# A change to a kernel

A Trainium2 kernel in raw Bass. Each change is traced through the code before it is run; then its result is given, and at the end why.

## The inputs

From the reference program:

~~~python
kernel_name = 'mk_seq_preln_d1_jaxref_r8_0c9815'
~~~

The reference program's inputs, by name, type and shape:

~~~text
L0_attn_x: float32 [1, 2048, 256]
L0_attn_Wq: float32 [256, 256]
L0_attn_Wk: float32 [64, 256]
L0_attn_Wv: float32 [64, 256]
L0_attn_Wp: float32 [256, 256]
L0_ffn_gate_w: float32 [16, 256]
L0_ffn_w_gate_up: float32 [16, 256, 352]
L0_ffn_w_down: float32 [16, 176, 256]
L0_ffn_shared_gate_up: float32 [256, 704]
L0_ffn_shared_down: float32 [352, 256]
~~~

## The kernel

This version passes the check below. Parts that the changes do not touch are left out, as marked.

~~~python
import math
from contextlib import ExitStack
import concourse.bass as bass
from concourse import mybir
F32 = mybir.dt.float32
BF16 = mybir.dt.bfloat16
I32 = mybir.dt.int32
U32 = mybir.dt.uint32
ALU = mybir.AluOpType
ACT = mybir.ActivationFunctionType
AX = mybir.AxisListType
P = 128
T, C = 2048, 256
NT = T // P
HQ, HK, D = 16, 4, 16
GH = HQ // HK
HALF = D // 2
QKV = (HQ + 2 * HK) * D
KC = C // P
NCH, CT, CW = 4, 4, 512
NP_ = 6
KROW = NP_ * D
MROW = 3
SROW = KROW + MROW
# ... lines 25 to 38 left out
CHUNKS = [0, 2, 3, 1]
# ... lines 40 to 44 left out
UNITS = [(c, g) for c in CHUNKS for g in range(HK)]
def key_blocks(c):
    return CT * (c + 1)
STEPS = [(u, j) for u, (c, g) in enumerate(UNITS) for j in range(key_blocks(c))]
PIECES = [(u, hh, r, k) for u, (c, g) in enumerate(UNITS) for r in range(CT) for hh in range(GH)
          for k in range(c + 1)]
STEPS_TO = [sum(1 for s in STEPS if s[0] <= u) for u in range(len(UNITS))]
PIECES_TO = [sum(1 for a in PIECES if a[0] <= u) for u in range(len(UNITS))]
DIAG = [m for m, (u, j) in enumerate(STEPS) if j >= CT * UNITS[u][0]]
def attention_order():
# ... lines 55 to 58 left out
    length = [1.0 - max(0, j - CT * UNITS[u][0]) / CT for u, j in STEPS]
    start = [sum(length[:m]) for m in range(len(STEPS))]
    work = [0.15 + (1.0 if k < UNITS[u][0] else (r + 1) / CT) for u, hh, r, k in PIECES]
# ... lines 62 to 64 left out
    first = [start[STEPS_TO[u] - key_blocks(c)] for u, (c, g) in enumerate(UNITS)]
    taken = 0
    def take_piece(now):
# ... lines 68 to 71 left out
        if taken == PIECES_TO[u]:
            order.append(("split", u))
            later.append((now + TO_SHIFT, ("shift", u, 0)))
            later.append((now + TO_SHIFT + APART, ("shift", u, 1)))
    def take_maxima(now, ahead, unit):
        nonlocal taken
        left = [(done_to[PIECES_TO[v]] - done_to[taken]) / max(first[v] - AHEAD - now, 1e-3)
                for v in range(unit + 1, len(UNITS)) if PIECES_TO[v] > taken]
# ... lines 80 to 84 left out
    def take(u, now):
        order.append(("take", u))
        later.append((now + 1.0, ("turn", u)))
        if u % HK == HK - 1:
            n = u // HK
            for k in range(4):
                later.append((now + 2.0 + k, (("turn_out", "project")[k // 2], n, k % 2)))
            for k, e in enumerate((("stats", n), ("root", n), ("norm", n), ("apply", n), ("turn_x", n, 0),
                                   ("turn_x", n, 1), ("logits", n), ("rank", n))):
# ... lines 94 to 100 left out
    for c in range(PREP, NCH):
        for f in range(NFILL):
# ... lines 103 to 105 left out
            while quota > 0 and taken < PIECES_TO[DEEP - 1]:
# ... lines 107 to 110 left out
    while taken < PIECES_TO[0]:
        take_piece(now)
    take_later(now, ("shift", 0))
    order.append(("score", 0, 0))
    order.append(("score", 0, 1))
    for m, (u, j) in enumerate(STEPS):
        more = m + 1 < len(STEPS)
        q = length[m] / 4
        take_later(start[m], ("shift", STEPS[m + 1][0]) if more and STEPS[m + 1][1] == 0 else ())
# ... lines 120 to 125 left out
        if more:
            order.append(("score", m + 1, 1))
        take_maxima(start[m] + 2 * q, q, u)
        if m:
            order.append(("values", m - 1, 1))
        take_maxima(start[m] + 3 * q, q, u)
        if m in STEPS_TO:
            take(u - 1, start[m])
    n = LAST
    order += [("up", 0), ("values", m, 0), ("values", m, 1), ("take", u), ("up", 1), ("turn", u), ("gate", 0),
              ("turn_out", n, 0), ("turn_out", n, 1), ("up", 2), ("project", n, 0), ("project", n, 1), ("down", 0),
              ("gate", 1), ("stats", n), ("root", n), ("norm", n), ("apply", n), ("up", 3), ("down", 1),
              ("gate", 2), ("turn_x", n, 0), ("turn_x", n, 1), ("up", 4), ("logits", n), ("rank", n), ("routes",),
              ("down", 2), ("gate", 3), ("places",), ("up", 5), ("down", 3), ("gate", 4), ("slot_onehots",),
              ("up", 6), ("pos_onehots",), ("down", 4)]
    return order
DEEP = 5
NFILL = (HQ + HK) // 2
PREP = 2
ORDER = attention_order()
USES = [e for e in ORDER + [("tokens",)] if e[0] in ("max", "shift", "turn", "turn_out", "project", "turn_x",
                                                    "logits", "places", "tokens")]
RBANKS = 3
# ... lines 149 to 155 stand in the diff
            step(t, t % RING, t // RING, lambda d, t=t: t + d < SLOTS)
    loops = (SLOTS - 3) // RING - 1
    straight(0, RING)
    with fori(0, loops) as b:
        for q in range(RING):
            step(RING + q + RING * b, q, 1 + b, lambda d: True)
    straight(RING + RING * loops, SLOTS)
def program(nc, x, wqkv, wp, rope, wgate, wgu, wdn, wsgu, wsdn, out):
    with ExitStack() as ctx:
        def sb(name, shape, dt=F32):
            return ctx.enter_context(nc.sbuf_tensor(name, shape, dt))
        def sem(name):
            return ctx.enter_context(nc.semaphore(name))
        ps = ctx.enter_context(nc.psum_tensor("ps", [P, 8, 512], F32))
        SCB, OB = 3, 7
        x_sb = sb("x_sb", [P, NT, C])
        xn = sb("xn", [P, NT, C])
        wp_sb = sb("wp_sb", [P, KC, C])
        rope_sb = sb("rope_sb", [P, NT, 3, HALF])
        big = sb("big", [P, (HQ + HK) * T], BF16)
        Qs = big[:, 0:HQ * T].rearrange("p (h t) -> p h t", h=HQ)
        Ks = big[:, HQ * T:].rearrange("p (h t) -> p h t", h=HK)
        bigf = big[:, :].bitcast(F32)
# ... lines 179 to 189 left out
        Qn = [piece(HQ * PARTW // 2).bitcast(BF16).rearrange("p (h n) -> p h n", h=HQ), Qs[:, :, T - CW:T - CW + PARTW]]
        Kn = [piece(HK * PARTW // 2).bitcast(BF16).rearrange("p (h n) -> p h n", h=HK), Ks[:, :, T - CW:T - CW + PARTW]]
# ... lines 192 to 195 left out
        V = sb("V", [P, NT, HK, VC])
# ... lines 197 to 206 left out
        probs = sb("probs", [P, PSLOT, GH, CW])
        scratch = probs[:, :, :, :].rearrange("p s h t -> p (s h t)")
        RQ = CT * (HQ + HK) * D
# ... lines 210 to 214 left out
        maskq = sb("maskq", [P, 2 * CW - P])
        junk = sb("junk", [P, 2, CW])
        part = sb("part", [P, DEEP, GH, CT, NCH])
        neg = sb("neg", [P, DEEP, GH, CT])
        nd1 = sb("nd1", [P, DEEP, GH, CT])
        nd2 = sb("nd2", [P, DEEP, GH, CT])
        M3 = sb("M3", [P, DEEP, GH, CT, 4], BF16)
        OT = sb("OT", [P, CW])
        rden = sb("rden", [P, CT, GH])
# ... lines 224 to 258 left out
        before = sb("before", [P, P], BF16)
# ... lines 260 to 290 left out
        ln_step = sem("ln_step")
        ln_step2 = sem("ln_step2")
        std_done = sem("std_done")
        xn_ready = sem("xn_ready")
        xnT_ps = sem("xnT_ps")
        xnT_ready = sem("xnT_ready")
        qkv_ps = sem("qkv_ps")
        v_ready = sem("v_ready")
        rope_step = sem("rope_step")
        qpart = sem("qpart")
        kpart = sem("kpart")
        split_step = sem("split_step")
        k_step = sem("k_step")
        stack_ready = sem("stack_ready")
        stack_ps = sem("stack_ps")
        stack_even = sem("stack_even")
        stack_odd = sem("stack_odd")
        neg_ready = sem("neg_ready")
        neg_step = sem("neg_step")
        m3_ready = sem("m3_ready")
        s_ready = sem("s_ready")
        exp_done = sem("exp_done")
        masked = sem("masked")
        pv_done = sem("pv_done")
# ... lines 315 to 320 stand in the diff
        expert_w = sem("expert_w")
        stats2 = sem("stats2")
        var2_ready = sem("var2_ready")
        std2_done = sem("std2_done")
        ln2_step = sem("ln2_step")
        xn2_ready = sem("xn2_ready")
        route = sem("route")
        lexp_done = sem("lexp_done")
        hots_ready = sem("hots_ready")
        slots_ready = sem("slots_ready")
        dest_ready = sem("dest_ready")
        xg_in = [sem(f"xg_in{q}") for q in range(RING)]
        xt_ready = sem("xt_ready")
        xt_taken = sem("xt_taken")
        gu_ready = sem("gu_ready")
        silu_done = sem("silu_done")
        h_ready = sem("h_ready")
        th_ready = sem("th_ready")
        ht_taken = sem("ht_taken")
        ht_full = sem("ht_full")
        dn_ready = sem("dn_ready")
        y_taken = sem("y_taken")
        tok_ready = sem("tok_ready")
        onehots = sem("onehots")
        xd_out = sem("xd_out")
        places_step = sem("places_step")
        y_out = [sem(f"y_out{q}") for q in range(RING)]
        yg_in = [sem(f"yg_in{q}") for q in range(YG)]
        mixed = sem("mixed")
        out_done = sem("out_done")
        block = ctx.enter_context(nc.Block())
        x_v = x.rearrange("(i p) c -> p i c", p=P)
        out_v = out.rearrange("(i p) c -> p i c", p=P)
        xd_v = xd.rearrange("(i p) c -> p i c", p=P)
        RANKS = 2 * CT + 3
# ... lines 356 to 361 stand in the diff
                sp.dma_start(x_sb[:, CT * c:CT * c + CT, :], x_v[:, CT * c:CT * c + CT, :]).then_inc(x_in[c], 16)
                if c == 0:
                    sp.dma_start(wqkv_sb[:, :, :], wqkv).then_inc(w_in, 16)
                    sp.dma_start(rope_sb[:, :, :, :], rope).then_inc(w_in, 16)
            sp.dma_start(wp_sb[:, :, :], wp).then_inc(w_in, 16)
            sp.dma_start(wgate_sb[:, :, :], wgate).then_inc(ffn_w, 16)
            sp.dma_start(wsgu_sb[:, :, :], wsgu).then_inc(ffn_w, 16)
            sp.dma_start(wsdn_sb[:, 0:SH - 1, :], wsdn[0:(SH - 1) * P, :].rearrange("(k p) n -> p k n", p=P)).then_inc(ffn_w, 16)
            sp.dma_start(wsdn_sb[0:SREST, SH - 1, :], wsdn[(SH - 1) * P:, :]).then_inc(ffn_w, 16)
            sp.wait_ge(s_ready, 2 * len(STEPS))
            sp.dma_start(wgu_sb, wgu).then_inc(expert_w, 16)
            sp.dma_start(wdn_sb, wdn).then_inc(expert_w, 16)
            def slot_out(t, q, turn, live):
                sp.wait_ge(y_taken, EARLY + t + 1)
                sp.dma_start(ys[bass.ds(t * P, P), :], yb[:, q, :]).then_inc(y_out[q], 16)
            ring_loop(sp.Fori, slot_out)
            for i in range(0, NT, 2):
                sp.wait_ge(mixed, TOPK * (i + 2))
                j = TILES[i]
                sp.dma_start(out_v[:, j:j + 2, :], x_sb[:, j:j + 2, :]).then_inc(out_done, 16)
            sp.wait_ge(out_done, 16 * NT // 2)
        @block.gpsimd
        def _(pool):
# ... lines 385 to 393 left out
            pool.affine_select(out=maskq[:, CW - P:CW], in_=maskq[:, CW - P:CW], compare_op=ALU.is_ge, fill=NEG,
# ... lines 395 to 412 left out
            for e in ORDER:
                if e[0] == "split":
                    u, b = e[1], e[1] % DEEP
                    pool.wait_ge(neg_ready, u + 1)
                    if u >= DEEP:
                        pool.wait_ge(ring_ready, 1 + USE["shift", u - DEEP, 1])
# ... lines 419 to 427 left out
                elif e[0] == "values" and e[2] == 0 and e[1] in DIAG:
                    m = e[1]
                    u, j = STEPS[m]
                    lo = P * (j - CT * UNITS[u][0])
                    pool.wait_ge(exp_done, 2 * m + 2)
                    pr = probs[:, m % PSLOT, :, lo:lo + P]
                    pool.affine_select(out=pr, in_=pr, compare_op=ALU.is_ge, fill=0.0, base=0,
                                       pattern=[[0, GH], [1, P]], channel_multiplier=-1).then_inc(masked, 1)
# ... lines 436 to 453 left out
        def _(act):
# ... lines 455 to 457 left out
            def take_xnT(c):
                for h in range(2):
# ... lines 460 to 462 left out
                    act.activation(xnT[:, 2 * h:2 * h + 2, :, :],
                                   ps[:, h, :].rearrange("p (i k t) -> p i k t", i=2, k=KC), ACT.Copy).then_inc(xnT_ready, 1)
            def values(c):
# ... lines 466 to 468 left out
                act.activation(V[:, CT * c:CT * c + CT, :, 0:D],
                               ps[:, 2:6, (HQ + HK) * D:QKV].rearrange("p i (g d) -> p i g d", g=HK),
                               ACT.Copy).then_inc(v_ready, 1)
            def first_part(c, i):
# ... lines 473 to 476 left out
                act.activation(part_of(Qn, c, i, slice(0, 3)), src[:, i, 0:HQ, :].unsqueeze(2).to_broadcast([P, HQ, 3, D]),
                               ACT.Copy).then_inc(qpart, 1)
                act.activation(part_of(Kn, c, i, slice(0, 6, 3)), src[:, i, HQ:, :].unsqueeze(2).to_broadcast([P, HK, 2, D]),
                               ACT.Copy).then_inc(kpart, 1)
                act.activation(part_of(Kn, c, i, slice(5, 6)), src[:, i, HQ:, :].unsqueeze(2), ACT.Copy).then_inc(kpart, 1)
            def second_parts(c):
                act.wait_ge(split_step, 2 * CT * c + CT)
                for i in range(CT):
                    act.activation(part_of(Qn, c, i, slice(3, 5)), res[:, i, 0:HQ, :].unsqueeze(2).to_broadcast([P, HQ, 2, D]),
                                   ACT.Copy).then_inc(qpart, 1)
                    act.activation(part_of(Kn, c, i, slice(1, 6, 3))[:, :, 0:2], res[:, i, HQ:, :].unsqueeze(2).to_broadcast([P, HK, 2, D]),
                                   ACT.Copy).then_inc(kpart, 1)
            def take_stack(c, f):
                act.wait_ge(stack_ps, NFILL * c + f + 1)
                dst = Qs[0:KROW, 2 * f:2 * f + 2] if f < HQ // 2 else Ks[0:KROW, 2 * f - HQ:2 * f - HQ + 2]
                act.activation(dst[:, :, CW * c:CW * c + CW],
                               ps[0:KROW, 7, :].bitcast(BF16).rearrange("p (h t) -> p h t", h=2),
                               ACT.Copy).then_inc(stack_odd, 1)
# ... lines 495 to 513 left out
                    second_parts(c + 1)
                take_stack(c, f)
                if c + 1 < NCH and f in (1, 3):
                    first_part(c + 1, 1 + f // 2)
                if c + 1 < NCH and f == 3:
                    first_part(c + 1, 3)
            for c in range(PREP):
                for f in range(NFILL):
                    stack_step(c, f)
            def silu(n, b, w):
                act.wait_ge(gu_ready, n + 1)
                if not isinstance(n, int) or n >= 2:
                    act.wait_ge(h_ready, n - 1)
                act.activation(gate_act[:, b, 0:w], ps[:, GB + b, 0:w], ACT.Silu).then_inc(silu_done, 1)
            def take_hidden(n, b, shared=False):
                act.wait_ge(th_ready, n + 1)
                if not isinstance(n, int) or n >= 2:
                    act.wait_ge(dn_ready, n - 1)
                if shared:
                    full = (SH - 1) * P
                    act.activation(hT[:, b, 0:full], ps[:, TB, 0:full], ACT.Copy).then_inc(ht_full, 1)
                    act.activation(hT[0:SREST, b, full:full + P], ps[0:SREST, TB, full:full + P], ACT.Copy).then_inc(ht_taken, 1)
                else:
                    act.activation(hT[0:IH, b, 0:2 * P], ps[0:IH, TB, 0:2 * P], ACT.Copy).then_inc(ht_taken, 1)
# ... lines 538 to 543 stand in the diff
                    take_hidden(e[1], e[1] % 2, True)
                elif e[0] == "take":
                    u = e[1]
                    act.wait_ge(pv_done, STEPS_TO[u])
                    if u:
                        act.wait_ge(ring_ready, 1 + USE["turn", u - 1])
                    act.activation(OT[:, :], ps[:, OB, :], ACT.Copy).then_inc(o_copied, 1)
                elif e[0] == "root":
                    n, c = e[1], CHUNKS[e[1]]
                    act.wait_ge(var2_ready, n + 1)
                    act.activation(std[:, CT * c:CT * c + CT], var[:, CT * c:CT * c + CT], ACT.Sqrt).then_inc(std2_done, 1)
                elif e[0] == "apply":
                    n, c = e[1], CHUNKS[e[1]]
                    act.wait_ge(ln2_step, 6 * n + 6)
                    for i in range(CT * c, CT * c + CT):
                        act.activation(xn[:, i, :], x_sb[:, i, :], ACT.Identity, bias=nmr[:, i:i + 1],
                                       scale=rstd[:, i:i + 1]).then_inc(xn2_ready, 1)
                elif e[0] == "logits":
                    n, c = e[1], CHUNKS[e[1]]
                    act.wait_ge(xn2_ready, CT * (n + 1))
                    act.dma_start(xd_v[:, CT * c:CT * c + CT, :], xn[:, CT * c:CT * c + CT, :]).then_inc(xd_out, 16)
                if e[0] != "score":
                    continue
                _, m, h = e
                u, j = STEPS[m]
                lo = max(0, P * (j - CT * UNITS[u][0]))
# ... lines 570 to 572 left out
                act.activation(probs[:, m % PSLOT, 2 * h:2 * h + 2, lo:CW],
                               ps[:, SCB + 2 * h:SCB + 2 * h + 2, lo:CW], ACT.Exp, scale=SCALE).then_inc(exp_done, 1)
# ... lines 575 to 580 left out
            def routed(t, q, turn, live):
# ... lines 582 to 589 left out
        def _(dve):
# ... lines 591 to 619 left out
            def rotate(c, steps=range(5)):
                s = 5 * c
                dst = qk[c % 2]
                src = ps[:, 2:6, 0:(HQ + HK) * D].rearrange("p i (h d) -> p i h d", d=D)
                shape = [P, CT, HQ + HK, HALF]
# ... lines 625 to 660 left out
            def take_stack(c, f):
                dve.wait_ge(stack_ps, NFILL * c + f + 1)
                dst = Qs[0:KROW, 2 * f:2 * f + 2] if f < HQ // 2 else Ks[0:KROW, 2 * f - HQ:2 * f - HQ + 2]
                dve.tensor_copy(dst[:, :, CW * c:CW * c + CW],
                                ps[0:KROW, 6, :].bitcast(BF16).rearrange("p (h t) -> p h t", h=2)).then_inc(stack_even, 1)
# ... lines 666 to 670 left out
            dve.memset(Ks[KROW:P, :, 0:T - CW], 1.0).then_inc(ones_set, 1)
# ... lines 672 to 705 left out
            def places():
                bank = ps[:, BANK["places",], :]
                dve.wait_ge(ring_ready, USE["places",] + 1)
                dve.tensor_scalar(cnt_i[:, :], bank[:, NT * E:(NT + 1) * E], P - 1.0, None, ALU.add).then_inc(places_step, 1)
# ... lines 710 to 724 left out
                dve.tensor_tensor(where[:, :, :], bank[:, 0:NT * E].rearrange("p (i e) -> p i e", i=NT),
# ... lines 726 to 730 left out
                dve.nop().then_inc(ring_used, 1)
# ... lines 732 to 762 left out
            def tokens():
                bank = ps[:, BANK["tokens",], :]
                dve.wait_ge(ring_ready, USE["tokens",] + 1)
                dve.tensor_copy(tok_p[:, :], bank[:, 0:SLOTS]).then_inc(places_step, 1)
                dve.wait_ge(places_step, 21)
                dve.tensor_tensor(tok_i[:, :], tok_p[:, :], bank[:, SLOTS:2 * SLOTS], ALU.add).then_inc(tok_ready, 1)
                dve.wait_ge(tok_ready, 1)
                dve.nop().then_inc(ring_used, 1)
            def weights():
                dve.wait_ge(lexp_done, 1)
                dve.tensor_reduce(lsum[:, :], lexp[:, :, 0:E], AX.X, ALU.add).then_inc(places_step, 1)
                dve.wait_ge(places_step, 22)
                dve.reciprocal(wtok[:, 0, :], lsum[:, :]).then_inc(places_step, 1)
                dve.wait_ge(places_step, 23)
                dve.tensor_tensor(wtok[:, 1, :], wtok[:, 0, :], lexp[:, :, E], ALU.mult).then_inc(places_step, 1)
            def gate(n, b, up):
                w = up.shape[1]
                dve.wait_ge(silu_done, n + 1)
                if not isinstance(n, int) or n >= 2:
                    dve.wait_ge(th_ready, n - 1)
                dve.tensor_tensor(hidden[:, b, 0:w], gate_act[:, b, 0:w], up, ALU.mult).then_inc(h_ready, 1)
            def shared_gate(n):
                gate(n, n % 2, ps[:, UB + n % 2, 0:SI])
            def routed_gate(n, b):
                gate(n, b, ps[:, GB + b, I:2 * I])
            def take_slot(s, b):
                dve.wait_ge(xt_ready, s + 1)
                if not isinstance(s, int) or s >= 2:
                    dve.wait_ge(gu_ready, EARLY + s - 1)
                dve.tensor_copy(xgT[:, b, :], ps[:, XB + b, 0:KC * P]).then_inc(xt_taken, 1)
            def add_shared(n):
                i = TILES[n] if n < EARLY else TILES[n - SLOTS]
# ... lines 795 to 801 stand in the diff
                    stack_step(e[1], e[2])
                elif e[0] == "gate":
                    shared_gate(e[1])
                elif e[0] == "down":
                    add_shared(e[1])
                elif e[0] == "routes":
                    routes()
                elif e[0] == "places":
                    places()
                elif e[0] == "slot_onehots":
                    slot_onehots()
                elif e[0] == "pos_onehots":
                    pos_onehots()
                elif e[0] == "ones":
                    dve.wait_ge(stack_odd, NCH * NFILL // 2)
                    dve.wait_ge(stack_even, NCH * NFILL // 2)
                    dve.memset(Ks[KROW:P, :, T - CW:T], 1.0).then_inc(ones_set, 1)
                elif e[0] == "max":
                    n = e[1]
                    u, hh, r, k = PIECES[n]
                    c = UNITS[u][0]
                    w = CW if k < c else P * (r + 1)
                    src = bank[:, 0:w]
                    if k < c:
# ... lines 826 to 832 stand in the diff
                    u = e[1]
                    c = UNITS[u][0]
                    dve.wait_ge(ring_used, USE["max", PIECES_TO[u] - 1] + 1)
                    if u >= DEEP:
# ... lines 837 to 855 stand in the diff
                        dve.wait_ge(ring_ready, 1 + USE["turn_out", u // HK - 1, 1])
                    dve.tensor_tensor(
                        attn[:, :, GH * D * g:GH * D * (g + 1)].rearrange("p i (h d) -> p i h d", h=GH), o[:, :, :, 0:D],
                        rden[:, :, :].unsqueeze(3).to_broadcast([P, CT, GH, D]), ALU.mult).then_inc(ring_used, 1)
                elif e[0] == "turn_out":
                    _, n, h = e
                    if n:
                        dve.wait_ge(ring_ready, 1 + USE["project", n - 1, h])
                    dve.tensor_copy(aT[:, 2 * h:2 * h + 2, :, :], bank.rearrange("p (i k t) -> p i k t", i=2, k=KC)
                                    ).then_inc(ring_used, 1)
                elif e[0] == "project":
                    _, n, h = e
                    c = CHUNKS[n]
                    xt = x_sb[:, CT * c + 2 * h:CT * c + 2 * h + 2, :]
                    dve.wait_ge(xn_ready, NT)
                    dve.tensor_tensor(xt, bank.rearrange("p (i n) -> p i n", i=2), xt, ALU.add
                                      ).then_inc(x2_done, 1)
                    dve.wait_ge(x2_done, 2 * n + h + 1)
                    dve.nop().then_inc(ring_used, 1)
                elif e[0] == "stats":
                    n, c = e[1], CHUNKS[e[1]]
                    dve.wait_ge(x2_done, 2 * n + 2)
                    for i in range(CT * c, CT * c + CT):
                        dve.bn_stats(stats[:, i, :], x_sb[:, i, :]).then_inc(stats2, 1)
                    for i in range(CT):
                        dve.wait_ge(stats2, 2 * CT * n + i + 1)
                        dve.bn_aggr(mv[:, CT * c + i, :], stats[:, CT * c + i, :]).then_inc(stats2, 1)
                    dve.wait_ge(stats2, 2 * CT * (n + 1))
                    dve.tensor_scalar(var[:, CT * c:CT * c + CT], mv[:, CT * c:CT * c + CT, 1], EPS, None,
                                      ALU.add).then_inc(var2_ready, 1)
                elif e[0] == "norm":
                    n, c = e[1], CHUNKS[e[1]]
                    newton(slice(CT * c, CT * c + CT), std2_done, n + 1, ln2_step, 6 * n)
                    dve.wait_ge(ln2_step, 6 * n + 5)
                    dve.scalar_tensor_tensor(out=nmr[:, CT * c:CT * c + CT], in0=mv[:, CT * c:CT * c + CT, 0], scalar=-1.0,
                                             in1=rstd[:, CT * c:CT * c + CT], op0=ALU.mult, op1=ALU.mult
                                             ).then_inc(ln2_step, 1)
                elif e[0] == "turn_x":
                    _, n, h = e
                    i = CT * CHUNKS[n] + 2 * h
                    dve.tensor_copy(xT_all[:, i:i + 2, :, :], bank.rearrange("p (i k t) -> p i k t", i=2, k=KC)
                                    ).then_inc(ring_used, 1)
                elif e[0] == "logits":
                    c = CHUNKS[e[1]]
                    dve.wait_ge(consts, 17)
                    dve.tensor_copy(lg[:, CT * c:CT * c + CT, :], bank[:, 0:CT * E].rearrange("p (i e) -> p i e", i=CT)
                                    ).then_inc(ring_used, 1)
# ... lines 903 to 909 stand in the diff
                    dve.tensor_tensor(lsub[:, t, 0:E], lg[:, t, :], top[:, t, 0:1].to_broadcast([P, CT, E]),
                                      ALU.subtract).then_inc(route, 1)
                    dve.tensor_tensor(lsub[:, t, E:E + 1], top[:, t, 1:2], top[:, t, 0:1], ALU.subtract).then_inc(route, 1)
                    for i in range(CT * c, CT * c + CT):
                        dve.max_index(top_i[:, i, :], top[:, i, :], lg[:, i, :]).then_inc(route, 1)
                    dve.wait_ge(route, RANKS * n + 2 * CT + 2)
                    dve.tensor_copy(top_f[:, t, :], top_i[:, t, 0:TOPK]).then_inc(route, 1)
            shared_gate(MIXED_IN)
            slot_experts()
            tokens()
            for n in range(MIXED_IN, EARLY):
                if n + 1 < EARLY:
                    shared_gate(n + 1)
                else:
                    routed_gate(n + 1, 0)
                if n >= EARLY - 3:
                    take_slot(n - EARLY + 3, (n - EARLY + 3) % 2)
                add_shared(n)
                if n == EARLY - 3:
                    weights()
            def routed(t, q, turn, live):
                n = EARLY + t
                if live(1):
# ... lines 933 to 938 left out
                if not isinstance(t, int) or t >= RING:
                    dve.wait_ge(y_out[q], 16 * turn)
                dve.tensor_copy(yb[:, q, :], ps[:, DB, 0:C]).then_inc(y_taken, 1)
# ... lines 942 to 957 left out
        def _(pe):
            def turn_x(c):
                for h in range(2):
# ... lines 961 to 963 left out
                    for i in range(2):
                        for k in range(KC):
                            t = pe.transpose(ps[:, h, (2 * i + k) * P:(2 * i + k + 1) * P],
                                             xn[:, CT * c + 2 * h + i, k * P:(k + 1) * P], identf[:, :])
                    t.then_inc(xnT_ps, 1)
            def project_qkv(c, i):
                if i == 0 and c == 0:
                    pe.wait_ge(w_in, 48)
                elif i == 0:
# ... lines 973 to 975 left out
                for k in range(KC):
                    m = pe.matmul(ps[:, 2 + i, 0:QKV], xnT[:, i, k, :], wqkv_sb[:, k, :],
                                  start=(k == 0), stop=(k == KC - 1))
                m.then_inc(qkv_ps, 1)
            def turn_stack(c, f):
# ... lines 981 to 988 left out
                bank = ps[0:KROW, 6 + f % 2, :].bitcast(BF16)
                for h in range(2):
                    for i in range(CT):
                        hh = 2 * f + h
                        src = Qn[c % 2][:, hh, :] if hh < HQ else Kn[c % 2][:, hh - HQ, :]
                        t = pe.transpose(bank[:, (CT * h + i) * P:(CT * h + i + 1) * P],
                                         src[:, i * KROW:(i + 1) * KROW], identb[:, :])
                t.then_inc(stack_ps, 1)
            pe.wait_ge(consts, 8)
            for c in range(2):
                turn_x(c)
                for i in range(CT):
                    project_qkv(c, i)
            def stack_step(c, f):
                if c + 2 < NCH and f == 0:
                    turn_x(c + 2)
                turn_stack(c, f)
                if c + 2 < NCH and 0 < f <= CT:
                    project_qkv(c + 2, f - 1)
            for c in range(PREP):
                for f in range(NFILL):
                    stack_step(c, f)
            def shared_up(n):
                i = TILES[n] if n < EARLY else TILES[n - SLOTS]
                if n >= 2:
                    pe.wait_ge(h_ready, n - 1)
                else:
                    pe.wait_ge(exp_done, 2 * len(STEPS))
                for half in range(2):
                    for k in range(KC):
                        m = pe.matmul(ps[:, (GB, UB)[half] + n % 2, 0:SI], xT_all[:, i, k, :],
                                      wsgu_sb[:, k, half * SI:(half + 1) * SI], start=(k == 0), stop=(k == KC - 1))
# ... lines 1021 to 1027 stand in the diff
                pe.wait_ge(hots_ready, 1)
                pe.wait_ge(consts, 17)
                pe.matmul(bank[:, 0:(NT + 1) * E], before[:, :], hots[:, :, :].rearrange("p i e -> p (i e)"),
                          start=True, stop=False)
                for i in range(NT):
                    t = pe.matmul(bank[:, (i + 1) * E:(NT + 1) * E].rearrange("p (i e) -> p i e", e=E), onesb[:, :],
                                  hots[:, i:i + 1, :].to_broadcast([P, NT - i, E]), start=False, stop=(i == NT - 1))
                t.then_inc(ring_ready, 1)
            def tokens():
                bank = free_bank(("tokens",))
                pe.wait_ge(onehots, 2 + TOPK + TOPK * NT)
                for n in range(TOPK * NT):
                    t = pe.matmul(bank[:, 0:2 * SLOTS], pos_hot[:, n, :], slot_val[:, n, :],
                                  start=(n == 0), stop=(n == TOPK * NT - 1))
                t.then_inc(ring_ready, 1)
            def turn_hidden(n, b, shared=False):
                pe.wait_ge(h_ready, n + 1)
                if not isinstance(n, int) or n >= 1:
                    pe.wait_ge(ht_taken, n)
                for k in range(SH if shared else 2):
                    lo, hi = (k * P, min((k + 1) * P, SI)) if shared else (k * IH, (k + 1) * IH)
                    t = pe.transpose(ps[0:hi - lo, TB, k * P:(k + 1) * P], hidden[:, b, lo:hi], identf[:, :])
                t.then_inc(th_ready, 1)
            def shared_down(n):
# ... lines 1052 to 1055 left out
                for k in range(SH):
                    rows = P if k < SH - 1 else SREST
                    m = pe.matmul(ps[:, DB, 0:C], hT[0:rows, n % 2, k * P:(k + 1) * P], wsdn_sb[0:rows, k, :],
                                  start=(k == 0), stop=(k == SH - 1))
                m.then_inc(dn_ready, 1)
            for e in ORDER:
                if e in USE:
                    bank = free_bank(e)
                if e[0] == "stack":
                    stack_step(e[1], e[2])
                elif e[0] == "max":
# ... lines 1067 to 1070 left out
                        pe.wait_ge(rope_step, 5 * NCH)
                    u, hh, r, k = PIECES[n]
                    c, g = UNITS[u]
                    w = CW if k < c else P * (r + 1)
                    t = (CT * c + r) * P
                    pe.matmul(bank[:, 0:w], Qs[0:KROW, GH * g + hh, t:t + P],
                              Ks[0:KROW, g, CW * k:CW * k + w], start=True, stop=True).then_inc(ring_ready, 1)
                elif e[0] == "shift":
                    _, u, h = e
                    pe.wait_ge(m3_ready, u + 1)
                    rows = bank[KROW:SROW, :].bitcast(BF16)
                    for q in range(2):
                        for r in range(CT):
                            t = pe.transpose(rows[:, (CT * q + r) * P:(CT * q + r + 1) * P],
                                             M3[:, u % DEEP, 2 * h + q, r, 0:MROW], identb[:, :])
                    t.then_inc(ring_ready, 1)
                elif e[0] == "score":
                    _, m, h = e
                    u, j = STEPS[m]
                    c, g = UNITS[u]
                    lo = max(0, P * (j - CT * c))
                    if m == 0 and h == 0:
                        pe.wait_ge(ones_set, 2)
# ... lines 1094 to 1100 stand in the diff
                        s = pe.matmul(ps[:, SCB + 2 * h + q, lo:CW], Ks[0:SROW, g, P * j:P * j + P],
                                      Qs[0:SROW, GH * g + 2 * h + q, CW * c + lo:CW * (c + 1)], start=True, stop=True)
                    s.then_inc(s_ready, 1)
                elif e[0] == "values":
                    _, m, h = e
                    u, j = STEPS[m]
                    c, g = UNITS[u]
                    lo, hi = max(h * CW // 2, P * (j - CT * c)), (h + 1) * CW // 2
                    if m in DIAG:
                        pe.wait_ge(masked, DIAG.index(m) + 1)
                    else:
                        pe.wait_ge(exp_done, 2 * m + 2)
                    if j == 0 and u:
                        pe.wait_ge(o_copied, u)
                    for hh in range(GH):
                        if lo < hi:
                            o = pe.matmul(ps[VC * hh:VC * hh + VC, OB, lo:hi], V[:, j, g, :], probs[:, m % PSLOT, hh, lo:hi],
                                          start=(j == 0 and h == 0), stop=(j == key_blocks(c) - 1),
                                          skip_group_check=True)
                    if h == 1:
                        o.then_inc(pv_done, 1)
                elif e[0] == "turn":
                    u = e[1]
                    pe.wait_ge(o_copied, u + 1)
                    for i in range(CT):
                        t = pe.transpose(bank[:, i * P:(i + 1) * P], OT[:, i * P:(i + 1) * P], identf[:, :])
# ... lines 1127 to 1133 stand in the diff
                                             attn[:, 2 * h + i, k * P:(k + 1) * P], identf[:, :])
# ... lines 1135 to 1141 stand in the diff
                                          start=(i == 0 and k == 0), stop=(k == KC - 1), skip_group_check=True)
                    t.then_inc(ring_ready, 1)
                elif e[0] == "turn_x":
                    _, n, h = e
                    pe.wait_ge(xn2_ready, CT * n + 2 * h + 2)
                    for i in range(2):
                        for k in range(KC):
                            t = pe.transpose(bank[:, (2 * i + k) * P:(2 * i + k + 1) * P],
                                             xn[:, CT * CHUNKS[n] + 2 * h + i, k * P:(k + 1) * P], identf[:, :])
                    t.then_inc(ring_ready, 1)
                elif e[0] == "logits":
                    pe.wait_ge(ring_used, 1 + USE["turn_x", e[1], 1])
                    pe.wait_ge(ffn_w, 64)
                    for i in range(CT):
                        for k in range(KC):
                            t = pe.matmul(bank[:, i * E:(i + 1) * E], xT_all[:, CT * CHUNKS[e[1]] + i, k, :], wgate_sb[:, k, :],
                                          start=(i == 0 and k == 0), stop=(k == KC - 1), skip_group_check=True)
                    t.then_inc(ring_ready, 1)
                elif e[0] == "up":
                    shared_up(e[1])
                elif e[0] == "gate":
# ... lines 1163 to 1169 stand in the diff
            def turn_slot(s, q, turn):
                pe.wait_ge(xg_in[q], 16 * (turn + 1))
                if not isinstance(s, int) or s >= 2:
                    pe.wait_ge(xt_taken, s - 1)
                for k in range(KC):
                    m = pe.transpose(ps[:, XB + q % 2, k * P:(k + 1) * P], xg[:, q, k * P:(k + 1) * P], identf[:, :])
                m.then_inc(xt_ready, 1)
            expert_reg = [pe.alloc_register(f"expert{q}") for q in range(RING)]
            def load_expert(s, q):
                pe.reg_load(expert_reg[q], s_exp_i[0:1, bass.ds(s, 1)])
            def routed_up(s, q, b):
                e = pe.snap(expert_reg[q], min_val=0, max_val=E - 1)
                pe.wait_ge(xt_taken, s + 1)
                pe.wait_ge(h_ready, EARLY + s - 1)
                for k in range(KC):
                    m = pe.matmul(ps[:, GB + b, 0:2 * I], xgT[:, b, k * P:(k + 1) * P],
                                  wgu_sb[:, bass.ds(e, 1), k, :], start=(k == 0), stop=(k == KC - 1))
                m.then_inc(gu_ready, 1)
            tokens()
            for n in range(MIXED_IN, EARLY):
                turn_hidden(n, n % 2, True)
                if n + 2 < EARLY:
                    shared_up(n + 2)
                else:
                    if n + 2 == EARLY:
                        pe.wait_ge(expert_w, 32)
                        pe.wait_ge(slots_ready, 1)
                        load_expert(0, 0)
# ... lines 1198 to 1204 stand in the diff
            def routed(t, q, turn, live):
                n = EARLY + t
                turn_hidden(n, q % 2)
                if live(2):
                    routed_up(t + 2, (q + 2) % RING, q % 2)
                    if live(3):
                        load_expert(t + 3, (q + 3) % RING)
                else:
                    shared_up(n + 2)
                if live(3):
                    turn_slot(t + 3, (q + 3) % RING, turn + (q + 3) // RING)
                e = pe.snap(expert_reg[q], min_val=0, max_val=E - 1)
                pe.wait_ge(ht_taken, n + 1)
                pe.wait_ge(y_taken, n)
                for k in range(2):
                    m = pe.matmul(ps[:, DB, 0:C], hT[0:IH, q % 2, k * P:(k + 1) * P],
                                  wdn_sb[:, bass.ds(e, 1), k, :], start=(k == 0), stop=(k == 1))
                m.then_inc(dn_ready, 1)
            ring_loop(pe.Fori, routed)
            for n in range(LATE0, LATE0 + NT - EARLY):
                turn_hidden(n, n % 2, True)
                if n + 2 < LATE0 + NT - EARLY:
                    shared_up(n + 2)
# ... lines 1228 to 1234 left out
def layout(inputs):
    import numpy as np
    a = {k: np.asarray(v) for k, v in inputs.items()}
# ... lines 1238 to 1245 left out
def kernel(**inputs):
# ... lines 1247 to 1250 left out
    args = {k: nc.dram_tensor(k, v.shape, mybir.dt.from_np(v.dtype), kind="ExternalInput").ap() for k, v in arrays.items()}
# ... lines 1252 to 1255 left out
~~~

## The check

Each version is built for the chip and then run in the instruction-level simulator with its race detector on. The run must end, and the outputs must be finite and agree with the reference within bounds. A version can fail by a data race, a semaphore race, a deadlock, NaN or inf, wrong values, a read of memory that it has not written, or a refusal by the build. The simulator fills memory that was never written with NaN and refuses most reads of bytes that still belong to an earlier tile.

## Change 1, to the kernel above

~~~diff
--- before.py
+++ after.py
@@ -149,7 +149,10 @@
 RING_END = USES.index(("turn", len(UNITS) - 1))
 BANK = {e: n % RBANKS if n < RING_END else 1 + n % 2 for n, e in enumerate(USES)}
 USE = {e: n for n, e in enumerate(USES)}
-BEFORE = {e: max([0] + [i + 1 for i in range(n) if BANK[USES[i]] == BANK[e]]) for e, n in USE.items()}
+BEFORE = {e: next((USES[i] for i in reversed(range(n)) if BANK[USES[i]] == BANK[e]), None) for e, n in USE.items()}
+BY_ACT = ("shift",)
+def nth(e):
+    return sum(1 for x in USES[:USE[e] + 1] if (x[0] in BY_ACT) == (e[0] in BY_ACT))
 def ring_loop(fori, step):
     def straight(t0, t1):
         for t in range(t0, t1):
@@ -315,6 +318,7 @@
         o_copied = sem("o_copied")
         ring_ready = sem("ring_ready")
         ring_used = sem("ring_used")
+        ring_taken = sem("ring_taken")
         rden_ready = sem("rden_ready")
         x2_done = sem("x2_done")
         ffn_w = sem("ffn_w")
@@ -356,6 +360,8 @@
         R = RANKS * NCH
         LOG_P = int(math.log2(P))
         GB, UB, TB, DB, XB = SCB, SCB + 2, 7, 0, 1
+        def used(*e):
+            return (ring_taken if e[0] in BY_ACT else ring_used), nth(e)
         @block.sync
         def _(sp):
             for c in range(NCH):
@@ -538,6 +544,14 @@
             for e in ORDER:
                 if e[0] == "stack":
                     stack_step(e[1], e[2])
+                elif e[0] == "shift":
+                    _, u, h = e
+                    c, g = UNITS[u]
+                    h0 = GH * g + 2 * h
+                    act.wait_ge(ring_ready, USE[e] + 1)
+                    act.activation(Qs[KROW:SROW, h0:h0 + 2, CW * c:CW * c + CW],
+                                   ps[KROW:SROW, BANK[e], :].bitcast(BF16).rearrange("p (h t) -> p h t", h=2),
+                                   ACT.Copy).then_inc(ring_taken, 1)
                 elif e[0] == "up":
                     silu(e[1], e[1] % 2, SI)
                 elif e[0] == "gate":
@@ -795,7 +809,7 @@
                 dve.wait_ge(dn_ready, n + 1)
                 dve.tensor_tensor(x_sb[:, i, :], ps[:, DB, 0:C], x_sb[:, i, :], ALU.add).then_inc(y_taken, 1)
             for e in ORDER:
-                if e in USE:
+                if e in USE and e[0] not in BY_ACT:
                     dve.wait_ge(ring_ready, USE[e] + 1)
                     bank = ps[:, BANK[e], :]
                 if e[0] == "stack":
@@ -826,7 +840,7 @@
                         dve.tensor_reduce(part[:, u % DEEP, hh, r, k:k + 1], src, AX.X, ALU.max).then_inc(ring_used, 1)
                     else:
                         if n >= 2:
-                            dve.wait_ge(ring_used, USE["max", n - 2] + 1)
+                            dve.wait_ge(*used("max", n - 2))
                         dve.tensor_tensor_reduce(junk[:, n % 2, 0:w], src, maskq[:, CW - w:CW], 1.0, 3 * NEG, ALU.add,
                                                  ALU.max, part[:, u % DEEP, hh, r, k:k + 1]).then_inc(ring_used, 1)
                 elif e[0] == "split":
@@ -837,19 +851,12 @@
                         dve.wait_ge(m3_ready, u - DEEP + 1)
                     dve.tensor_reduce(neg[:, u % DEEP], part[:, u % DEEP, :, :, 0:c + 1], AX.X, ALU.max,
                                       negate=True).then_inc(neg_ready, 1)
-                elif e[0] == "shift":
-                    _, u, h = e
-                    c, g = UNITS[u]
-                    h0 = GH * g + 2 * h
-                    dve.tensor_copy(Qs[KROW:SROW, h0:h0 + 2, CW * c:CW * c + CW],
-                                    bank[KROW:SROW, :].bitcast(BF16).rearrange("p (h t) -> p h t", h=2)
-                                    ).then_inc(ring_used, 1)
                 elif e[0] == "turn":
                     u = e[1]
                     c, g = UNITS[u]
                     o = bank.rearrange("p (i h d) -> p i h d", i=CT, h=GH)
                     if u:
-                        dve.wait_ge(ring_used, USE["turn", u - 1] + 1)
+                        dve.wait_ge(*used("turn", u - 1))
                     dve.reciprocal(rden[:, :, :], o[:, :, :, D]).then_inc(rden_ready, 1)
                     dve.wait_ge(rden_ready, u + 1)
                     if g == 0 and u:
@@ -903,7 +910,7 @@
                 elif e[0] == "rank":
                     n, c = e[1], CHUNKS[e[1]]
                     t = slice(CT * c, CT * c + CT)
-                    dve.wait_ge(ring_used, USE["logits", n] + 1)
+                    dve.wait_ge(*used("logits", n))
                     for i in range(CT * c, CT * c + CT):
                         dve.max(top[:, i, :], lg[:, i, :]).then_inc(route, 1)
                     dve.wait_ge(route, RANKS * n + CT)
@@ -1021,7 +1028,7 @@
                 m.then_inc(gu_ready, 1)
             def free_bank(e):
                 if BEFORE[e]:
-                    pe.wait_ge(ring_used, BEFORE[e])
+                    pe.wait_ge(*used(*BEFORE[e]))
                 return ps[:, BANK[e], :]
             def places():
                 bank = free_bank(("places",))
@@ -1094,7 +1101,7 @@
                         pe.wait_ge(stack_even, NCH * NFILL // 2)
                         pe.wait_ge(stack_odd, NCH * NFILL // 2)
                     if j == 0 and h == 0:
-                        pe.wait_ge(ring_used, USE["shift", u, 1] + 1)
+                        pe.wait_ge(*used("shift", u, 1))
                     if m:
                         pe.wait_ge(exp_done, 2 * (m - 1) + h + 1)
                     for q in range(2):
@@ -1127,7 +1134,7 @@
                     t.then_inc(ring_ready, 1)
                 elif e[0] == "turn_out":
                     _, n, h = e
-                    pe.wait_ge(ring_used, 1 + USE["turn", HK * n + HK - 1])
+                    pe.wait_ge(*used("turn", HK * n + HK - 1))
                     for i in range(2):
                         for k in range(KC):
                             t = pe.transpose(bank[:, (2 * i + k) * P:(2 * i + k + 1) * P],
@@ -1135,7 +1142,7 @@
                     t.then_inc(ring_ready, 1)
                 elif e[0] == "project":
                     _, n, h = e
-                    pe.wait_ge(ring_used, 1 + USE["turn_out", n, h])
+                    pe.wait_ge(*used("turn_out", n, h))
                     for i in range(2):
                         for k in range(KC):
                             t = pe.matmul(bank[:, i * C:(i + 1) * C], aT[:, 2 * h + i, k, :], wp_sb[:, k, :],
@@ -1163,7 +1170,7 @@
                     turn_hidden(e[1], e[1] % 2, True)
                 elif e[0] == "down":
                     if e[1] == 0:
-                        pe.wait_ge(ring_used, RING_END)
+                        pe.wait_ge(*used(*[x for x in USES[:RING_END] if BANK[x] == DB][-1]))
                     shared_down(e[1])
                 elif e[0] == "places":
                     places()
@@ -1198,7 +1205,7 @@
                     routed_up(n + 2 - EARLY, n + 2 - EARLY, n % 2)
                     load_expert(n + 3 - EARLY, n + 3 - EARLY)
                 if n == EARLY - 3:
-                    pe.wait_ge(ring_used, len(USES))
+                    pe.wait_ge(*used("tokens"))
                 if n >= EARLY - 3:
                     turn_slot(n + 3 - EARLY, n + 3 - EARLY, 0)
                 shared_down(n)
~~~

### Trace

1. Hunks in order.
- Module head: `BEFORE` now holds the previous use of the same bank (or None). `BY_ACT = ("shift",)` and `nth(e)` are new.
- Semaphores: `ring_taken` is added.
- Program head: `used(*e)` gives `(ring_taken or ring_used, nth(e))`.
- ACT loop: a "shift" branch reads `ps[KROW:SROW, BANK[e], :]`, writes `Qs[KROW:SROW, ...]` and increments `ring_taken`.
- DVE loop head: the `ring_ready` wait and `bank` are skipped for shifts.
- DVE "max": the `junk` reuse wait goes through `used`.
- DVE "shift": the branch is removed; the "turn" wait goes through `used`.
- DVE "rank": the wait goes through `used("logits", n)`.
- PE: `free_bank`, the score's shift wait, "turn_out", "project", "down" 0 and the tokens wait go through `used`.

2. `nth` by hand. Suppose the uses run max 0 .. max 15, some further maxima, shift 0/0, shift 0/1, max k. Previously each use, whatever its kind, ended in one `ring_used` increment by DVE, so `USE[e] + 1` was the value after e. Now shifts increment `ring_taken`, and `ring_used` after a non-shift e equals `USE[e] + 1` minus the shifts before e. `nth` counts same-class uses up to and including e, which is exactly that. `used("shift", 0, 1)` gives `(ring_taken, 2)`. The key shapes match `USE`: `used("tokens")` makes `("tokens",)`, and `used(*BEFORE[e])` unpacks a full key.

3. `free_bank`. Is waiting only for the latest same-bank use enough? That use's own PE write had already waited for the one before it in the bank, so the chain is complete per bank. ACT releases a bank through `ring_taken` only after its copy completes, since the increment is on the activation itself. The first use of each bank has None, which is falsy, so no wait is issued. Closed.

4. The new ACT copy. The source is PSUM partitions 96..98, since KROW = 6*16 = 96 and SROW = 99. The bank holds 512 fp32, viewed as 1024 bf16, shaped (2, 512). The destination is 3 partitions x 2 heads x 512 bf16 in SBUF. ScalarE may read PSUM at any dtype by the Trainium skill's PSUM page, and the output is in SBUF, so the operands are legal. `act.wait_ge(ring_ready, USE[e] + 1)` uses the PE count, which still includes shifts because PE increments `ring_ready` for every use. The write precedes the score's read through `pe.wait_ge(*used("shift", u, 1))`: ACT increments in order, so 2(u+1) covers both halves.

5. Could this ACT write collide with the alternate `Qn` buffer inside `Qs[:, :, T - CW:...]`? Its last readers are the PE stack transposes. They precede, on PE, the shift transposes of chunk 3, the only ones whose copies write those columns; matmuls complete in program order there, and ACT waits on the later `ring_ready`. Closed.

6. "down" 0. `DB` is 0 in the tuple `GB, UB, TB, DB, XB = SCB, SCB + 2, 7, 0, 1`. The list picks the last use before `RING_END` in bank 0, and later uses go to banks 1 and 2. If that use is a shift the wait moves to `ring_taken`, otherwise to `ring_used`. Either way the count is reachable.

7. Are there `ring_used` waits that the diff leaves with the old count? The DVE "split" branch lies between two hunks and reads, unchanged: `dve.wait_ge(ring_used, USE["max", PIECES_TO[u] - 1] + 1)`. Hunk -826,7 ends at `elif e[0] == "split":` and the next hunk starts after `if u >= DEEP:`, so this line is not touched.

8. The split wait by hand. Units follow CHUNKS = [0, 2, 3, 1] with four groups each, and pieces per unit are CT*GH*(c+1): 16 for chunk 0, 48 for chunk 2. PIECES_TO = 16, 32, 48, 64, 112, 160, ...
- u = 0: its last max is max 15. The preparation adds shifts only through `later`, and shift 0 needs split 0 first, so no shift precedes max 15. The wait is `ring_used >= 16`, and it is met.
- u = 5: its last max is max 159. The preparation loop is bounded by `taken < PIECES_TO[DEEP - 1]`, i.e. taken < 112. The following `while taken < PIECES_TO[0]` concerns only 16. Then `take_later(now, ("shift", 0))` comes before the first scores, and the printed score wait on `("shift", 0, 1)` relies on it. Maxima 112..159 are taken after that by `take_maxima`. So at least shift 0/0 and shift 0/1 precede max 159 in `USES`.

9. The values at split 5. Let S >= 2 be the shifts ahead of max 159. DVE has issued one `ring_used` increment per non-shift use so far, i.e. at most USE["max", 159] + 1 - S, plus any use between max 159 and the split. The printed order code places the split right after the last piece inside `take_piece` (`if taken == PIECES_TO[u]: order.append(("split", u))`), so there is none between. The wait asks for USE["max", 159] + 1. With S = 2 and no turns the numbers are: 160 maxima, index 161, wait 162, value 160.

10. Could another engine supply the missing increments? Every `ring_used` increment printed is on `dve`, and ACT's shift goes to `ring_taken`. DVE stands at the wait, and its later increments lie behind it in its own stream. The wait can never pass, whatever the timing. An earlier split could already be stuck if a shift falls before its last max; lines 68 to 110 of the order are partly left out, so the exact first u is not fixed, but u = 5 is certain if none came sooner.

11. After that, `neg_ready` never reaches u + 1, Pool stops at its `pool.wait_ge(neg_ready, u + 1)`, M3 for that unit is never formed, PE stops at `pe.wait_ge(m3_ready, u + 1)` or at a ring bank, and ACT starves behind PE.

12. Remaining places. PE "logits" also keeps `pe.wait_ge(ring_used, 1 + USE["turn_x", e[1], 1])`. Many shifts precede turn_x 0, so this count is above what DVE reaches before it waits for that logits use through `ring_ready`. It would be a second cycle between PE and DVE, met later.

13. Weighing. The new ACT access is ordered by `ring_ready`, `ring_taken` and PE's waits, and no data race showed in the printed lines. The unconverted split wait is a self-wait that cannot be met on any schedule. The logits wait is the same fault met later. The forecast is a hang on DVE at a split no later than unit 5.

Verdict before the run: it deadlocks (chance of passing: 2 in 100).

### Result

The version deadlocked.

~~~text
DeadlockException: Deadlock detected!
simulate(): machine quiescent with 65 timeline(s) still parked — deadlock:
  core 0 I-194: parked on SemWait { wait: SyncWait { sync_type: semaphore, id: 125, ant_name: Some("neg_ready"), wait_mode: sem_ge_imm, wait_value: Some(2), wait_reg: None }, receive_overhead_ns: 35 }
  core 0 I-2563: parked on SemWait { wait: SyncWait { sync_type: semaphore, id: 134, ant_name: Some("ring_used"), wait_mode: sem_ge_imm, wait_value: Some(34), wait_reg: None }, receive_overhead_ns: 7 }
[cut]
~~~

## Trying a fix

Steps 7 to 10 hold this fault. DVE's `ring_used` wait for 34 is the split of unit 1: 32 maxima plus two shifts, while `ring_used` can reach only 32; Pool's `neg_ready` wait for 2 follows. The rest is cut. Step 12's logits wait needs the same conversion.

~~~diff
--- before.py
+++ after.py
@@ -847,5 +847,5 @@
                     u = e[1]
                     c = UNITS[u][0]
-                    dve.wait_ge(ring_used, USE["max", PIECES_TO[u] - 1] + 1)
+                    dve.wait_ge(*used("max", PIECES_TO[u] - 1))
                     if u >= DEEP:
                         dve.wait_ge(m3_ready, u - DEEP + 1)
@@ -1158,5 +1158,5 @@
                     t.then_inc(ring_ready, 1)
                 elif e[0] == "logits":
-                    pe.wait_ge(ring_used, 1 + USE["turn_x", e[1], 1])
+                    pe.wait_ge(*used("turn_x", e[1], 1))
                     pe.wait_ge(ffn_w, 64)
                     for i in range(CT):
~~~

Both counts now leave out the shifts, so the split of unit 1 asks for 32 and DVE has given 32. The logits wait likewise asks for what DVE reaches at its second turn_x. No printed wait keeps the old numbering. The remaining risks are a `ring_used` wait in a left-out line, or an order against ACT's writes to `Qs` that DVE once supplied; every printed reader waits on `ring_taken`, so a pass is the likelier outcome. Chance of passing: 85 in 100.

The patched version passed the check.

The run confirms that both converted waits can be met and that no further fault shows in the check; the patched version was not run on a chip. The patch cures the fault by correcting two counts, adds no order, and keeps the shift copies on ACT. The logits hunk was not tested alone, so the run does not prove that it was needed. No other printed wait keeps the old count.

## Why change 1 failed

A wait value may count only the increments made to that semaphore; the rule comes from the code. Before the change DVE's shift copies also incremented `ring_used`, so an index over all uses was the right count. A chip would hang too: the Trainium skill's page on debugging hangs lists unsatisfiable semaphore waits as a cause.

The trace in hindsight. Steps 7 to 10 decided it, and they hold. Step 8 proved the hang only by u = 5, and step 10 left the first u open because order lines are left out; the result settles it at u = 1. Step 9's 162 against 160 was a stated supposition and has the same gap of two.

Step 12's claim for turn_x 0 rested on left-out scheduling lines, since ring uses between turn_x and logits could add increments. It is certain for the last chunk: all 32 shifts come earlier, and only `("up", 4)`, not a ring use, separates the second turn_x from logits. That hang was not run, and the patched version has the wait converted.

To carry over. When some increments of a shared counting semaphore move to a new one, search for every wait on the old semaphore, including those outside the diff, and recount each value without the moved increments. Where such a wait also stood for a moved event, it must wait for that event on the new semaphore, unless another wait already orders it.
